# A change to a kernel

A Trainium2 kernel in Tile. Each change is traced through the code before it is run; then its result is given, and at the end why.

## The inputs

The reference program's inputs, by name, type and shape:

~~~text
x: float32 [1250, 512]
src: int32 [41250]
dst: int32 [41250]
L0_gnn_W1: float32 [512, 1024]
L0_gnn_att_src1: float32 [8, 128]
L0_gnn_att_dst1: float32 [8, 128]
L0_gnn_b1: float32 [1024]
L0_gnn_W2: float32 [1024, 512]
L0_gnn_att_src2: float32 [8, 64]
L0_gnn_att_dst2: float32 [8, 64]
L0_gnn_b2: float32 [512]
L1_gnn_Wq: float32 [2, 512, 512]
L1_gnn_bq: float32 [2, 512]
L1_gnn_Wk: float32 [2, 512, 512]
L1_gnn_Wv: float32 [2, 512, 512]
L1_gnn_Wo: float32 [2, 512, 512]
L1_gnn_bo: float32 [2, 512]
L1_gnn_W1: float32 [2, 256, 512]
L1_gnn_b1: float32 [2, 256]
L1_gnn_W2: float32 [2, 512, 256]
L1_gnn_b2: float32 [2, 512]
L1_gnn_g1: float32 [2, 512]
L1_gnn_beta1: float32 [2, 512]
L1_gnn_g2: float32 [2, 512]
L1_gnn_beta2: float32 [2, 512]
L1_gnn_ln_g: float32 [512]
L1_gnn_ln_b: float32 [512]
~~~

## The kernel

This version passes the check below. Parts that the changes do not touch are left out, as marked.

~~~python
import math
from contextlib import ExitStack
import concourse.bass as bass
import concourse.tile as tile
from concourse import mybir
from concourse._compat import with_exitstack
from concourse.masks import make_identity
F32 = mybir.dt.float32
F32R = mybir.dt.float32r
BF = mybir.dt.bfloat16
FP16 = mybir.dt.float16
I32 = mybir.dt.int32
# ... lines 13 to 17 left out
N = 1250
P = 125
NT = 10
D = 512
# ... lines 22 to 30 left out
def band(k):
    lo, hi = [], []
    for n in (k * W, (k + 1) * W):
        p = n / N
        m, sd = 33.0 * n, math.sqrt(40000.0 * p * (1 - p))
        lo.append(m - 4.0 * sd - 4)
        hi.append(m + 4.0 * sd + 4)
# ... lines 38 to 58 left out
def gnn(ctx: ExitStack, tc: tile.TileContext, x, xT, esrc, edst, W1, W1T, A1b, b1r, W2, W2T, A2b, b2r,
# ... lines 60 to 246 left out
            return pa.tile([128, N], F32, name="raw", bufs=3)
        raw = raw_tile()
# ... lines 249 to 340 left out
                O[h] = self.p.tile([P, N], F32, name="O", bufs=self.nO)
# ... lines 342 to 360 left out
    def transposed(pp, src):
        ts = []
        for b, (i0, i1) in enumerate(((0, 8), (8, 10))):
            t = pp.tile([128, 2, 512] if b == 0 else [P, 1, 512], F32, name="ptA" if b == 0 else "ptB",
                        bufs=transpose_p.bufs[b])[:P]
            for i in range(i0, i1):
                u = i - i0
                eng.tensor.transpose(t[:, u // 4, (u % 4) * P:(u % 4 + 1) * P], src[:, i * P:(i + 1) * P], ident[:P, :P])
            ts.append((t, i0, i1))
        return ts
    def transposed_out(ts, dst, engines=("a", "a")):
        for b, (t, i0, i1) in enumerate(ts):
            n = min(4, i1 - i0)
            sv = t[:, :, 0:n * P].rearrange("p a (b c) -> p a b c", c=P)
            dv = dst(i0, i1).rearrange("p (a b) c -> p a b c", b=n)
# ... lines 376 to 383 left out
    with sb("g1") as gp, psp("psg1") as pp:
# ... lines 385 to 387 left out
        transpose_p.bufs = (2, 1)
        st = {}
        def weights():
# ... lines 391 to 401 left out
            steps.append(lambda: split(W2h[:, :, D:], W2l[:, :, D:], A2s, None, tc.keep_in_program_order))
# ... lines 403 to 443 left out
        def pv(n):
# ... lines 445 to 466 left out
            if h % 4 == 3:
                fill.append(lambda: hidden(j, h // 4, y))
            if h == 7:
                fill.append(lambda: proj2(j, *st["hl", j], 0))
                fill.append(lambda: proj2(j, *st.pop(("hl", j)), 1))
# ... lines 472 to 483 left out
                    probs(n)
            elif n < U:
                probs(n)
            if n == 3:
                fill.extend(weights())
            if 2 <= n < U + 2:
                tr(n - 2)
            for _ in range(2 if len(fill) > 3 else 1):
                if fill:
                    fill.pop(0)()
            if n >= 3:
                pv(n - 3)
        while fill:
            fill.pop(0)()
        arow2 = gp.tile([16, N], F32, name="arow2", tag="ln", bufs=1)
        a_rows(acol2, arow2, ad[1], lambda: pp.tile([128, 4, 128], F32, name="psT", tag="yt", bufs=1))
    cp_pool.__exit__(None, None, None)
    hx_pool.__exit__(None, None, None)
    def rstd(pool, dst, var, n):
        np_ = var.shape[0]
        t = pool.tile([128, n], F32, name="rs_t", bufs=2)[:np_]
        y = pool.tile([128, n], F32, name="rs_y", bufs=2)[:np_]
        eng.scalar.activation(t, var, AF.Ln, bias=eps5[:np_])
        eng.scalar.activation(y, t, AF.Exp, scale=-0.5)
        eng.vector.scalar_tensor_tensor(t, var, 1e-5, y, op0=OP.add, op1=OP.mult)
        eng.vector.scalar_tensor_tensor(t, t, -0.5, y, op0=OP.mult, op1=OP.mult)
        eng.vector.scalar_tensor_tensor(dst, t, 1.5, y, op0=OP.add, op1=OP.mult)
    def stats(pool, src, dst):
        n = src.shape[-1]
        w = {512: 512, 1250: 250}[n]
        st_ = pool.tile([128, n // w, 6], F32, name="bst", bufs=2)[:src.shape[0]]
        for i in range(n // w):
            eng.vector.bn_stats(st_[:, i, :], src[:, i * w:(i + 1) * w])
        eng.vector.bn_aggr(dst, st_.rearrange("p a b -> p (a b)"))
    ahp = ctx.enter_context(sb("ahp", "right"))
    ah = ahp.tile([128, 4, N], F32R, name="ah")
    al = ahp.tile([128, 4, N], F32R, name="al")
    w0_pool = sb("w0", "right")
    w0 = w0_pool.__enter__()
    bqn = const.tile([128, 8], F32, name="bqn")
    eng.vector.tensor_scalar(bqn, vecs[:, 0:8], 0.125, None, op0=OP.mult)
    def qk_evac(pool, l, isq, m, c0, c1, ps):
        qh, ql, kh, kl = qkd[l]
        w = 512 if l else 2 * P
        th = pool.tile([128, w], F32R, name="th", bufs=4)[:, :c1 - c0]
        tl = pool.tile([128, w], F32R, name="tl", bufs=4)[:, :c1 - c0]
        bq = bqn[:, 4 * l + m:4 * l + m + 1]
        def hi():
            if isq:
                eng.scalar.activation(th, ps, AF.Identity, bias=bq)
            else:
                eng.scalar.activation(th, ps, AF.Copy)
            nc.sync.dma_start((qh if isq else kh)[m][:, c0:c1], th.bitcast(F32))
        def lo():
            if isq:
                eng.vector.scalar_tensor_tensor(tl, ps, bq, th.bitcast(F32), op0=OP.add, op1=OP.subtract)
            else:
                eng.vector.tensor_tensor(tl, ps, th.bitcast(F32), op=OP.subtract)
            nc.sync.dma_start((ql if isq else kl)[m][:, c0:c1], tl.bitcast(F32))
        return hi, lo
    with sb("g2") as gp, psp("psg2") as pp:
        ab2 = gp.tile([P, H, N], F32, name="ab2")
        G = Gat(gp, pp, ab2, acol2)
        G.nO = 4
        transpose_p.bufs = (2, 1)
        st = {}
        at_unit = {}
        def later(d, kind, f):
            at_unit.setdefault((st["n"] + d, kind), []).append(f)
        def load_l(j):
            Lt = gp.tile([P, N], F32, name="Lt", bufs=2)
            nc.sync.dma_start(Lt, dap(Ld, j * P * N, [[N, P], [1, N]]))
            nc.sync.dma_start(Lt[:, j * P:(j + 1) * P], dap(Dd, j * P * P, [[P, P], [1, P]]))
            return Lt
        def load_d(j):
            st["Ld"] = gp.tile([P, P], F32, name="Ldg", bufs=1)
            nc.sync.dma_start(st["Ld"], dap(Ld, j * P * (N + 1), [[N, P], [1, P]]))
        def turn_l(j, i0):
            n = min(4, NT - i0)
            t = pp.tile([P, 4, P], F32, name="pt", bufs=4)[:, 0:n]
# ... lines 564 to 570 stand in the diff
            eng.scalar.activation(lt, t, AF.Copy)
            nc.sync.dma_start(LTd[j // 2, :, i0:i0 + n, j % 2 * P:j % 2 * P + P], lt)
        def masked(b):
            j, m = divmod(b, 4)
            if b == 0:
                st["Ln"] = load_l(0)
                for h in range(H):
                    bcast_row(ab2, ad[1], h)
            if m == 0:
                load_d(j)
                st["L"] = st.pop("Ln")
                if j + 1 < NT:
                    st["Ln"] = load_l(j + 1)
                st["den", j] = gp.tile([P, H], F32, name="den", bufs=3)
            st["P", b], st["am"] = G.masked(j, [2 * m, 2 * m + 1], st["L"])
        def mix(b, u):
            h = 2 * (b % 4) + u
            G.mix(b // 4, h, st["P", b][h])
        def exp(b, u):
            h = 2 * (b % 4) + u
            G.exp(st["P", b][h], st["bs", b][:, u:u + 1], st["den", b // 4][:, h:h + 1])
        def tr(b):
            st.pop(("bs", b))
            Ps = st.pop(("P", b))
            PT = st["PT", b] = gp.tile([P, NT, 2, P], F32, name="PT", bufs=2)
            for u, h in enumerate(Ps):
                for i0, i1 in ((0, 4), (4, 8), (8, 10)):
                    t = pp.tile([P, 4, P], F32, name="pt", bufs=4)[:, 0:i1 - i0]
                    for i in range(i0, i1):
                        eng.tensor.transpose(t[:, i - i0], Ps[h][:, i * P:(i + 1) * P], ident[:P, :P])
                    eng.scalar.activation(PT[:, i0:i1, u], t, AF.Copy)
        def pv(b):
            j, m = divmod(b, 4)
            PT = st.pop(("PT", b))
            o = pp.tile([128, P], F32, name="o", bufs=1)
            for i in range(NT):
                for u in range(2):
                    c = (2 * m + u) * 64
                    eng.tensor.matmul(o[64 * u:64 * u + 64], hext2[:, i, c:c + 64], PT[:, i, u],
                                      start=(i == 0), stop=(i == NT - 1))
            ot = gp.tile([128, P], F32, name="ot", bufs=2)
            def turn_o():
                if m == 0:
                    st["nat", j] = pp.tile([P, D], F32, name="nat", bufs=1)
                eng.tensor.transpose(st["nat", j][:, 128 * m:128 * m + 128], ot, ident)
                if m == 3:
                    finish(j)
            later(1, "a", lambda: eng.scalar.activation(ot, o, AF.Copy))
            later(1, "t", turn_o)
        def finish(j):
            y = gp.tile([P, D], F32, name="y", bufs=2)
            sc = gp.tile([P, 8], F32, name="sc", bufs=2)
            xj = gp.tile([P, D], F32, name="xj", bufs=1)
            js = slice(j * P, (j + 1) * P)
            def norm_rows():
                nat = st.pop(("nat", j))
                rd = st.pop(("den", j))
                return [
                    lambda: eng.vector.tensor_scalar(rd, rd, 1e-16, None, op0=OP.add),
                    lambda: eng.vector.reciprocal(rd, rd),
                    lambda: eng.vector.tensor_tensor_reduce(
                        out=y.rearrange("p (a b) -> p a b", a=8), in0=nat.rearrange("p (a b) -> p a b", a=8),
                        in1=rd[:, :, None].to_broadcast([P, 8, 64]), scale=1.0, scalar=-3e38, op0=OP.mult, op1=OP.max,
                        accum_out=sc[:, 7:8]),
                    lambda: eng.vector.tensor_scalar(sc[:, 0:1], sc[:, 7:8], -1.0, None, op0=OP.mult)]
            def log_sum():
                ej = gp.tile([P, D], F32, name="ej", bufs=1)
                eng.scalar.activation(ej, y, AF.Exp, bias=sc[:, 0:1], accum_out=sc[:, 1:2])
                eng.scalar.activation(sc[:, 2:3], sc[:, 1:2], AF.Ln)
            def residual():
                return [
                    lambda: eng.vector.tensor_tensor(sc[:, 2:3], sc[:, 0:1], sc[:, 2:3], op=OP.subtract),
                    lambda: eng.vector.scalar_tensor_tensor(y, y, sc[:, 2:3], xj, op0=OP.add, op1=OP.add),
                    lambda: stats(gp, y, sc[:, 3:5])]
            def root():
                t = st["rs_t"] = gp.tile([P, 2], F32, name="rs_t", bufs=2)
                eng.scalar.activation(t[:, 0:1], sc[:, 4:5], AF.Ln, bias=eps5[:P])
                eng.scalar.activation(t[:, 1:2], t[:, 0:1], AF.Exp, scale=-0.5)
            def shift():
                t = st.pop("rs_t")
                def f(d, a, c, b, o):
                    return lambda: eng.vector.scalar_tensor_tensor(d, a, c, b, op0=o, op1=OP.mult)
                return [f(t[:, 0:1], sc[:, 4:5], 1e-5, t[:, 1:2], OP.add), f(t[:, 0:1], t[:, 0:1], -0.5, t[:, 1:2], OP.mult),
                        f(sc[:, 5:6], t[:, 0:1], 1.5, t[:, 1:2], OP.add), f(sc[:, 6:7], sc[:, 3:4], -1.0, sc[:, 5:6], OP.mult)]
            def scale():
                eng.scalar.activation(y, y, AF.Identity, scale=sc[:, 5:6], bias=sc[:, 6:7])
                nc.sync.dma_start(x1d[js, :], y)
            def turn():
                t = st["tT"] = pp.tile([128, 4, P], F32, name="tT", tag="pj", bufs=2)
                for m in range(4):
                    eng.tensor.transpose(t[:, m, :], y[:, m * 128:(m + 1) * 128], ident[:P, :P])
            def turned_hi():
                t = st["tT"]
                eng.scalar.activation(ah[:, :, js], t, AF.Copy)
                xs = gp.tile([128, 4, P], F32, name="xs", bufs=1)
                eng.scalar.activation(xs, t, AF.Copy)
                nc.sync.dma_start(xtd[:, :, js].rearrange("m p t -> p m t"), xs)
            def turned_lo():
                eng.vector.tensor_tensor(al[:, :, js], st.pop("tT"), ah[:, :, js].bitcast(F32), op=OP.subtract)
            nc.sync.dma_start(xj, x[js, :])
            later(1, "v*", norm_rows)
            later(2, "a", log_sum)
            later(2, "v*", residual)
            later(3, "a", root)
            later(3, "v*", shift)
            later(4, "a", scale)
            later(4, "t", turn)
            later(5, "a", turned_hi)
            later(5, "v", turned_lo)
            if j % 2:
                for q in range(8):
                    later(6 + q, "t", lambda q=q: proj("qk"[q % 2], q // 2, (j - 1) * P))
        W0 = {}
        def load_w0(nm, k):
            if nm not in W0:
                W0[nm] = [w0.tile([128, 4, D], F32R, name=f"w{nm}_{p}") for p in "hl"]
            wh, wl = W0[nm]
            sc = 0.125 if nm == "q" else 1.0
            raw = gp.tile([128, D], F32, name="raw", bufs=2)
            nc.sync.dma_start(raw, (WqT if nm == "q" else WkT)[0, k * 128:(k + 1) * 128, :])
            later(1, "a", lambda: eng.scalar.activation(wh[:, k], raw, AF.Copy, scale=sc))
            later(1, "v", lambda: eng.vector.scalar_tensor_tensor(wl[:, k], raw, sc, wh[:, k].bitcast(F32),
                                                                 op0=OP.mult, op1=OP.subtract))
        def proj(nm, m, c0):
            wh, wl = W0[nm]
            c1 = c0 + 2 * P
            drain = c1 == N
            ps = pp.tile([128, 512], F32, name="pj", tag="nat" if drain and st["d"] % 3 == 2 else "pj",
                         bufs=1 if drain and st["d"] % 3 == 2 else 2)[:, :c1 - c0]
            st["d"] += 1
            mm = slice(m * 128, (m + 1) * 128)
            mm3(ps, [((wh[:, k, mm], wl[:, k, mm]), (ah[:, k, c0:c1], al[:, k, c0:c1])) for k in range(4)])
            hi, lo = qk_evac(w0, 0, nm == "q", m, c0, c1, ps)
            later(1, "a", hi)
            later(1, "v", lo)
        U = 4 * NT
        st["d"] = 0
        for k in range(8):
            at_unit.setdefault((4 + k // 2 * 4, "p"), []).append(lambda k=k: load_w0("qk"[k // 4], k % 4))
        def run(kind):
            for f in at_unit.pop((st["n"], kind), ()):
                f()
        vq = []
        def spare(all=False):
            while vq:
                vq.pop(0)()
                if not all:
                    break
        eng.pin = True
        G.prepare()
        b = 0
        while b < U or at_unit:
            st["n"] = b
            run("p")
            run("a")
            for f in at_unit.pop((b, "v*"), ()):
                vq.extend(f())
            vq.extend(at_unit.pop((b, "v"), ()))
            if b < U:
                masked(b)
                spare()
                h = 2 * (b % 4)
                st["bs", b], (s1, s2) = G.shift(b // 4, [h, h + 1], st.pop("am"))
                s1()
                mix(b, 0)
                s2()
                spare()
                mix(b, 1)
            spare(True)
            if 1 <= b < U + 1:
                tr(b - 1)
            if 2 <= b < U + 2:
# ... lines 743 to 754 stand in the diff
    w0_pool.__exit__(None, None, None)
    vp = ctx.enter_context(sb("vp"))
    vt = vp.tile([P, NT, D], F32, name="vt")
    vp.tile([128, 192], F32, name="gap")
    sp = ctx.enter_context(sb("slots"))
    def slot(name):
        return sp.tile([128, 2 * N], F32R, name=name, tag="slot", bufs=4)
    K2s = []
    for i in range(2):
        t = sp.tile([128, 2, N], F32R, name=f"K2{i}")
        for hh in range(2):
            eng.vector.tensor_copy(t[0:4, hh], sel[:, 64 * hh:64 * hh + 1].to_broadcast([4, N]))
        K2s.append(t)
    def weight(dram_ap, kc, n, name, scale=None, pin=False):
        h_ = slot(name + "h")
        if kc * n > N:
            l_ = slot(name + "l")[:, 0:kc * n].rearrange("p (k n) -> p k n", k=kc)
        else:
            l_ = h_[:, N:N + kc * n].rearrange("p (k n) -> p k n", k=kc)
        h_ = h_[:, 0:kc * n].rearrange("p (k n) -> p k n", k=kc)
        w = 1024 // n
        def step(k):
            raw = sp.tile([128, 1024], F32, name="raw", bufs=3).rearrange("p (k n) -> p k n", k=w)
            nc.sync.dma_start(raw, dram_ap[k * 128:(k + w) * 128, :].rearrange("(k p) n -> p k n", p=128))
            split(h_[:, k:k + w], l_[:, k:k + w], raw, scale, tc.keep_in_program_order if pin else None)
        return (h_, l_), [lambda k=k: step(k) for k in range(0, kc, w)]
    def wqkv(l):
        W = {}
        steps = []
        for n, a, sc in (("q", WqT, -0.125), ("k", WkT, None), ("v", WvT, None)):
            W[n], s_ = weight(a[l], 4, 512, "w" + n, sc)
            steps.append(s_)
        return W, steps
    def dense(pp, w_, xs, groups, done, after=(), add=None):
        after = list(after)
        for grp in groups:
            pss = [pp.tile([128, 512], F32, name="pf", bufs=dense.bufs) for _ in grp]
            if add is not None:
                for r in range(2):
                    for (m, c), ps in zip(grp, pss):
                        c0, c1 = PCS[c]
                        eng.tensor.matmul(ps[:, :c1 - c0], identr, add[r][:, m, c0:c1], start=(r == 0), stop=False)
            for i, (k, xh, xl) in enumerate(xs):
                for (m, c), ps in zip(grp, pss):
                    c0, c1 = PCS[c]
                    mm = slice(m * 128, (m + 1) * 128)
                    mm3(ps[:, :c1 - c0], [((w_[0][:, k, mm], w_[1][:, k, mm]), (xh[:, c0:c1], xl[:, c0:c1]))],
                        first=(i == 0 and add is None), last=(i == len(xs) - 1))
            for (m, c), ps in zip(grp, pss):
                c0, c1 = PCS[c]
                done(m, c0, c1, ps[:, :c1 - c0])
            if after:
                after.pop(0)()
        for f in after:
            f()
    dense.bufs = 8
    def rows(*ms):
        return [(m, c) for m in ms for c in range(3)]
    def blocks(h_, l_, pos=lambda k: k, n=4):
        return [(k, h_[:, pos(k)], l_[:, pos(k)]) for k in range(n)]
    def bnorm(pool, y, l, gn, en, m):
        mv = pool.tile([128, 2], F32, name="bmv", bufs=2)
        stats(pool, y, mv)
        rs = pool.tile([128, 2], F32, name="brs", bufs=3)
        rstd(pool, rs[:, 0:1], mv[:, 1:2], 1)
        eng.vector.tensor_tensor(rs[:, 0:1], rs[:, 0:1], vcol(gn, l, m), op=OP.mult)
        eng.vector.scalar_tensor_tensor(rs[:, 1:2], mv[:, 0:1], -1.0, rs[:, 0:1], op0=OP.mult, op1=OP.mult)
        eng.vector.tensor_tensor(rs[:, 1:2], vcol(en, l, m), rs[:, 1:2], op=OP.add)
        return rs
    def k_load(l, m):
        _, _, kh, kl = qkd[l]
        K1, K2 = slot("K1").rearrange("p (a b) -> p a b", a=2), K2s[m % 2]
        def put(dst, src):
            return lambda: nc.sync.dma_start(dst.bitcast(F32), src[m].rearrange("(h p) s -> p h s", h=2))
        return (K1, K2), [put(K1[0:64], kh), put(K1[64:128], kh), put(K2[4:68], kl)]
    def second(m):
        return (m + 2) % 4
    def final_norms(fp, st1, x1s, lg):
        mv = fp.tile([P, NT, 2], F32, name="mv")
        rs = fp.tile([P, 2, NT], F32, name="rs")
# ... lines 835 to 865 left out
    for l in range(2):
# ... lines 867 to 883 left out
        with sb(f"at{l}") as at, psp(f"psat{l}") as pp:
# ... lines 885 to 890 left out
                t = sp.tile([128, 1024], F32, name="raw", bufs=3)[:P].rearrange("p (a b) -> p a b", a=2)
# ... lines 892 to 915 left out
            def load_col(n, k):
                t = st["LT", n, k] = at.tile([P, 2, 250], F32, name="lt", bufs=LTB)
# ... lines 918 to 936 left out
            def scores(n, k):
# ... lines 938 to 947 left out
                lt = st.pop(("LT", n, k)).rearrange("p a b -> p (a b)")
                eng.vector.tensor_tensor(wf, t[:, :, 0:500], lt[:, None].to_broadcast([P, 2, 500]), op=OP.subtract)
# ... lines 950 to 1052 left out
        with sb(f"ff{l}") as fp, psp(f"psff{l}") as pp:
# ... lines 1054 to 1068 left out
            def stage1(bn, gn, en, norm):
                def done(m, c0, c1, ps):
# ... lines 1071 to 1076 left out
                    if c1 == N:
                        fin = norm(*pend.pop(0)) if pend else None
                        pend.append((m, bnorm(fp, xt[:, m], l, gn, en, m)))
# ... lines 1080 to 1091 left out
            def norm2(m, rs):
# ... lines 1093 to 1096 left out
                def fin():
# ... lines 1098 to 1100 left out
                    else:
                        late.append(lambda: turn_back(m))
# ... lines 1103 to 1120 left out
            if l:
# ... lines 1122 to 1125 left out
                x1s.append(sp.tile([128, 1024], F32, name="raw", bufs=3)[:P].rearrange("p (a b) -> p a b", a=2))
# ... lines 1127 to 1161 left out
def _build(arrays):
# ... lines 1163 to 1165 left out
    args = [nc.dram_tensor(f"in_{n}_dram", arrays[n].shape, mybir.dt.from_np(arrays[n].dtype),
                           kind="ExternalInput").ap() for n in _ORDER]
    args.append(nc.dram_tensor("out_0_dram", (N, D), mybir.dt.from_np(np.dtype("float32")),
# ... lines 1169 to 1178 left out
~~~

## The check

Each version is built for the chip and then run in the instruction-level simulator with its race detector on. The run must end, and the outputs must be finite and agree with the reference within bounds. A version can fail by a data race, a semaphore race, a deadlock, NaN or inf, wrong values, a read of memory that it has not written, or a refusal by the build. The simulator fills memory that was never written with NaN and refuses most reads of bytes that still belong to an earlier tile. Tile gives a tile its slot at its first write; tiles of one tag take their slots in the order in which the code first writes them, while other ready work may be reordered; a deadlock over slots is found when the kernel is built. The race detector takes semaphore waits and drains, with what follows from them, as order. Queue order serves between TensorE's matmuls and transposes, except in the row-tile case below; on another engine it does not order a compute instruction's write after an earlier compute instruction's read, whatever the distance. It also counts as data races, when nothing orders them, two engines on one PSUM bank and 32-partition quadrant, reads included; two matmuls from different row tiles of one tiling mode into one bank and quadrant; and two Pool instructions in which different Q7 cores both read or both write the same 16 partitions, the cores being counted from each operand's start partition. A wait on an engine's compute instruction covers its earlier compute instructions. Most reads of SBUF or PSUM bytes last written under another tensor's name are refused, padding included.

## Change 1, to the kernel above

~~~diff
--- before.py
+++ after.py
@@ -564,7 +564,7 @@
             for i in range(n):
                 src = st["L"][:, (i0 + i) * P:(i0 + i + 1) * P] if i0 + i != j else st["Ld"]
                 eng.tensor.transpose(t[:, i], src, ident[:P, :P])
-            return t
+            later(1, "a", lambda: turned_l(j, i0, t))
         def turned_l(j, i0, t):
             n = t.shape[1]
             lt = gp.tile([128, D], F32, name="raw", bufs=2)[:P, 0:n * P].rearrange("p (a b) -> p a b", b=P)
@@ -743,12 +743,10 @@
                 pv(b - 2)
             run("t")
             if b < U and b % 4:
-                lt = turn_l(b // 4, b % 4 * 4 - 4)
+                turn_l(b // 4, b % 4 * 4 - 4)
             if b < U:
                 exp(b, 0)
                 exp(b, 1)
-                if b % 4:
-                    turned_l(b // 4, b % 4 * 4 - 4, lt)
             b += 1
         eng.pin = False
     h2_pool.__exit__(None, None, None)
~~~

### Trace

1. The diff, hunk by hunk.
 - Hunk 1: `turn_l` no longer returns `t`; it calls `later(1, "a", lambda: turned_l(j, i0, t))`. Touched: the PSUM tile `t` of tag `pt` (bufs=4), and the key `(st["n"] + 1, "a")` of `at_unit`.
 - Hunk 2: the call in the unit loop drops `lt = ...`, and the direct `turned_l(b // 4, b % 4 * 4 - 4, lt)` after the `exp` calls goes. The evacuation of `t` into `lt` (SBUF, pool `gp`, name `raw`, bufs=2) and its DMA to `LTd` move to the next unit's `run("a")`.

2. Is the closure sound? `j`, `i0` and `t` are locals of each `turn_l` call, so each lambda holds its own values. The keys: unit 1 (i0=0) registers (2,"a"), unit 2 (i0=4) registers (3,"a"), unit 3 (i0=8) registers (4,"a"). Registration happens after `run("a")` of the current unit and targets the next, so no entry is lost. In the last group, unit 39 registers (40,"a"); the loop condition `b < U or at_unit` keeps unit 40 alive, inside the `gp` and `pp` contexts. Nothing is dropped.

3. Does the longer life of `t` run out of `pt` slots? Unit b writes `t` after `tr(b-1)`. Among the printed lines, the next `pt` first writes are those of `tr(b)` in unit b+1, traced after `run("a")` there, so the reader of `t` precedes them in code order. `tr` uses six tiles a unit over four slots, each read by the activation right behind its transposes. `pt` alone therefore makes no cycle.

4. Does `turn_l` still read the right `L` and `Ldg`? `src` is taken when `turn_l` is traced, in the same unit as before; `load_d` for the next j comes in the next group's `masked`. Those reads have not moved.

5. The SBUF tag `raw` in `gp`. Two writers share it by name: `lt = gp.tile([128, D], F32, name="raw", bufs=2)` in `turned_l`, and `raw = gp.tile([128, D], F32, name="raw", bufs=2)` in `load_w0`. Neither gives a tag, so both use the same two slots. `load_w0` is placed by `at_unit.setdefault((4 + k // 2 * 4, "p"), [])`: k=0,1 at unit 4; k=2,3 at 8; k=4,5 at 12; k=6,7 at 16. Each such unit takes two `raw` tiles, first written by the sync DMA. Their readers are `later(1, "a", ...)` on ScalarE and `later(1, "v", ...)` on VectorE, so in units 5, 9, 13 and 17.

6. Unit order before the change: `turned_l` ran at the end of units with `b % 4` of 1, 2 or 3. At unit 4 none ran; at unit 5 `run("a")` and `spare(True)` had traced both readers before `lt` was written. No `lt` came between a `load_w0` and its readers.

7. Unit order now, by hand.
 - Unit 2 "a": `lt` of i0=0, first slot. Unit 3 "a": `lt` of i0=4, second slot. Each is released by its DMA to `LTd`.
 - Unit 4: `run("p")` comes first. `load_w0(q,0)` and `load_w0(q,1)` write raw A and raw B, which take both slots.
 - Unit 4 `run("a")`: `turned_l(0, 8, t)` from unit 3 needs a third `raw` slot for `eng.scalar.activation(lt, t, AF.Copy)`.
 - Unit 5 `run("a")`: `eng.scalar.activation(wh[:, k], raw, AF.Copy, scale=sc)`, ScalarE's reader of A, then of B. The VectorE reader follows.

8. Can the third tile get a slot? First writes within a tag follow code order, so `lt` comes third and waits for A's release. That needs the ScalarE activation of unit 5, which stands behind the `lt` activation in the ScalarE code order. `eng.pin = True` is set before the loop; the body of `eng` is left out, but `split(..., tc.keep_in_program_order if pin else None)` shows what a pin means in this file. Under it, the `lt` copy waits for A's slot, and A's readers wait behind the `lt` copy on ScalarE: a cycle. Only if the scheduler could lift the unit 5 activation over the `lt` copy would it open. Units 8, 12 and 16 repeat the pattern.

9. Remaining places. The `LTd` destination and the shapes of `lt` are unchanged, and ScalarE may read PSUM. The moved DMA has no printed consumer inside this pool. No new race shows.

10. Weighing: the closures, `pt` and the tail close. The two-slot `raw` tag at unit 4 does not, and it is met when the build allocates slots, before any value is simulated. The forecast is a deadlock over slots found at build time; the residual doubt is the unprinted meaning of `eng.pin`.

Verdict before the run: it deadlocks (chance of passing: 7 in 100).

### Result

The version deadlocked.

~~~text
DeadlockException: Deadlock detected!
Tile Ldg_8417 (needed by I-8418, InstDMACopy from kernel.py::560) is waiting for a slot of tag 'Ldg' (without tag= or offset=, a tile's tag is its name) of pool 'g2' (bufs=1); all of that tag's slots are held by Ldg_8089.
Tile xj_8663 (needed by I-8664, InstDMACopy from kernel.py::670) is waiting for a slot of tag 'xj' (without tag= or offset=, a tile's tag is its name) of pool 'g2' (bufs=1); all of that tag's slots are held by xj_8316.
Tile raw_8086 (needed by I-8087, InstActivation from kernel.py::53) is waiting for a slot of tag 'raw' (without tag= or offset=, a tile's tag is its name) of pool 'g2' (bufs=2); all of that tag's slots are held by raw_8081, raw_8083.
Tile pt_8123 (needed by I-8124, InstMatmult from kernel.py::53) is waiting for a slot of tag 'pt' (without tag= or offset=, a tile's tag is its name) of pool 'psg2' (bufs=4); all of that tag's slots are held by pt_8074, pt_8107, pt_8113, pt_8119.
Tile Lt_8419 (needed by I-8420, InstDMACopy from kernel.py::555) is waiting for a slot of tag 'Lt' (without tag= or offset=, a tile's tag is its name) of pool 'g2' (bufs=2); all of that tag's slots are held by Lt_7858, Lt_8091.
Tile O_8170 (needed by I-8171, InstCustomDveAnt from kernel.py::53) is waiting for a slot of tag 'O' (without tag= or offset=, a tile's tag is its name) of pool 'g2' (bufs=4); all of that tag's slots are held by O_8009, O_8096, O_8098, O_8168.
If the tiles on a line above must be live at the same time, raise bufs= for their tag or give some of them another tag.
  line 1174, in kernel: nc = _build(arrays)
  line 1168, in _build: with tile.TileContext(nc) as tc:
~~~

## Trying a fix

Steps 7 and 8 found it: `raw_8086` is `lt`, and `raw_8081` and `raw_8083` are the two `load_w0` tiles. A repair must trace `turned_l` before those loads; swapping the two `run` calls does so at units 4, 8, 12 and 16 without another slot.

~~~diff
--- before.py
+++ after.py
@@ -722,6 +722,6 @@
         while b < U or at_unit:
             st["n"] = b
+            run("a")
             run("p")
-            run("a")
             for f in at_unit.pop((b, "v*"), ()):
                 vq.extend(f())
~~~

At unit 4 the third `lt` now waits only for the DMA of an earlier `lt`; the weight tiles follow, and their readers come at unit 5, before the next `lt` at unit 6. The keys stay valid, since `load_w0` registers for the next unit, and no memory is added. The other waiting tags look like consequences of the blocked ScalarE copy. A second cycle through the left-out body of `G` remains the small risk. Chance of passing: 90 in 100.

The patched version passed the check.

The pass confirms that tracing the deferred copy ahead of `load_w0` opens the cycle, and that the other waiting tags had no cycle of their own; it does not show why the scheduler kept ScalarE's order, and the patched version was not run on a chip. The patch cures the fault and keeps the whole change. It was not the only possible repair, as the "must" before the run had it: a third `raw` slot, or a tag of its own for `lt`, would also keep `lt` from waiting for a weight tile of the same unit, at the price of about 2 KiB more SBUF a partition, which would first have to be freed elsewhere; neither was run. It gives up some lead of the loads: at units 8, 12 and 16, as at 4, the second raw tile waits for that unit's `lt` to be stored.

## Why change 1 failed

The deciding rule comes from the check: tiles of one tag are first written in the order in which the code writes them, so an `lt` traced behind two loads cannot take a slot before one of them is read. Before the change, `lt` was traced at the end of units with `b % 4` of 1 to 3, after `spare(True)`, so it never fell between a load and its readers.

On a chip. The build stops while the instructions are being ordered, so no program exists and nothing reaches a chip.

The trace in hindsight. Step 7 decided it, and it holds: both `raw` slots taken in unit 4, the third tile wanted there, the freeing reader in unit 5. Step 8 rested on the left-out body of `eng` for whether the scheduler could lift the unit 5 activation over the `lt` copy; the result settles that it did not, while that `eng.pin` is the reason stays likely. Step 3 holds too: the patched version leaves `pt` at four slots and passes, so `pt` starved because `raw` did.

To carry over. When a write is deferred to a later unit, list every tile that shares its tag in the pool (its name, where no tag is given), and check, unit by unit, that the release of the slot it must take does not itself wait for the deferred write, whether through the order on its own engine or through another engine.
